# A change to a kernel

A Trainium2 kernel in raw Bass. Each change is traced through the code before it is run; then its result is given, and at the end why.

## The inputs

From the reference program:

~~~python
kernel_name = 'mk_xattn_ffn_d2_seqx_r8_1f18a5'
~~~

The reference program's inputs, by name, type and shape:

~~~text
x: float32 [8, 128, 128]
ctx_768: float32 [8, 128, 96]
L0_xattn_Wq: float32 [128, 128]
L0_xattn_bq: float32 [128]
L0_xattn_Wkv: float32 [256, 96]
L0_xattn_bkv: float32 [256]
L0_xattn_Wo: float32 [128, 128]
L0_xattn_bo: float32 [128]
L0_ffn_router_w: float32 [8, 128]
L0_ffn_expert_fc: float32 [8, 128, 512]
L0_ffn_expert_proj: float32 [8, 128, 512]
L1_xattn_Wq: float32 [128, 128]
L1_xattn_bq: float32 [128]
L1_xattn_Wk: float32 [96, 128]
L1_xattn_bk: float32 [128]
L1_xattn_Wv: float32 [96, 128]
L1_xattn_bv: float32 [128]
L1_xattn_Wo: float32 [128, 128]
L1_xattn_bo: float32 [128]
L1_ffn_Wg: float32 [128, 8]
L1_ffn_bg: float32 [8]
L1_ffn_W1: float32 [8, 128, 256]
L1_ffn_b1: float32 [8, 256]
L1_ffn_W2: float32 [8, 256, 128]
L1_ffn_b2: float32 [8, 128]
~~~

## The kernel

This version passes the check below. Parts that the changes do not touch are left out, as marked.

~~~python
import concourse.bass as bass
from concourse import mybir
from contextlib import ExitStack
import math
B, L, D = 8, 128, 128
M, DC = 128, 96
H, DH = 16, 8
E = 8
F0, F1 = 4 * D, 2 * D
N = B * L
P = 128
C0, C1 = F0 // P, F1 // P
HB = B // 2
HT = (N // 2 + E * (P - 1)) // P
TILES = 2 * HT
XS_PARTS = [(0, 2), (2, 6), (6, HT)]
SCALE = float(DH) ** -0.5
CLAMP = 10000.0 / SCALE
TEMP = 5.0
LAG = 4
YR = 6
VLAG = LAG + 1
STEPS = 2 * B + LAG + 3
PTR = 8
TRR = 4
FLOOR = 2.0 ** -96
FLOOR_SHIFT = -CLAMP + 96 * math.log(2.0) / SCALE
GATE_EPS = 1e-9
LN_EPS = 1e-5
A_COLS = dict(wk=512, wv=128, bk=4, bv=1, bq=4, wq=512)
R_COLS = dict(wo0=128, bo0=128, rw=8, wk=512, wv=128, wq=512, bq=4, bk=4, bv=1, wo1=128, bo1=128,
              wg=8, bg=8)
A_FIRST = 512 + 128 + 4 + 1
def columns(sizes):
    at, out = 0, {}
    for name, n in sizes.items():
        out[name] = (at, at + n)
        at += n
    return out, at
A_AT, A_N = columns(A_COLS)
R_AT, R_N = columns(R_COLS)
def build(nc, x_in, ctx_in, wa_in, wr_in, fc_in, proj_in, w1_in, w2_in, b2_in, out):
    fp32, bf16, i32 = mybir.dt.float32, mybir.dt.bfloat16, mybir.dt.int32
    ALU, ACT, AX = mybir.AluOpType, mybir.ActivationFunctionType, mybir.AxisListType.X
    AXY = mybir.AxisListType.XY
    slots_x = [nc.dram_tensor(f"slots_x{h}", (HT * P, D + 1), fp32, kind="Internal").ap() for h in range(2)]
    moe_y = [nc.dram_tensor(f"moe_y{h}", (HB * L + HT * P, D), fp32, kind="Internal").ap() for h in range(2)]
    ctx = ExitStack()
    with ctx:
        def sb(name, shape, dt=fp32):
            return ctx.enter_context(nc.sbuf_tensor(name, shape, dt))
        def sem(name):
            return ctx.enter_context(nc.semaphore(name))
# ... lines 54 to 56 left out
        before = sb("before", [P, P], bf16)
# ... lines 58 to 71 left out
        def wcol(layer, name):
            if layer == 0 and name in A_AT:
                lo, hi = A_AT[name]
                return wa[:, lo:hi]
            lo, hi = R_AT[name + str(layer) if name in ("wo", "bo") else name]
            return wr[:, lo:hi]
        xr = sb("xr", [P, B, D])
# ... lines 79 to 84 left out
        work2 = sb("work2", [P, 2048])
        mx = sb("mx", [P, B, H])
        mT = sb("mT", [H, TRR, L])
        PT = sb("PT", [P, PTR, 512])
# ... lines 89 to 91 left out
        OT = sb("OT", [P, B, L])
# ... lines 93 to 134 left out
        ps = ctx.enter_context(nc.psum_tensor("ps", [P, 8, 512], fp32))
# ... lines 136 to 141 left out
        dve_chain, act_chain, pool_chain = sem("dve_chain"), sem("act_chain"), sem("pool_chain")
        ln_var, ln_rstd, ln_norm, ln_tr, ln_xT = (sem(n) for n in ("ln_var", "ln_rstd", "ln_norm", "ln_tr", "ln_xT"))
        bo_added = sem("bo_added")
        k_ps, k_sb, v_ps, v_sb, q_ps, q_sb = (sem(n) for n in ("k_ps", "k_sb", "v_ps", "v_sb", "q_ps", "q_sb"))
        guard_in, guard_cnt, guard_tot, nan_known, ot_guarded = (
            sem(n) for n in ("guard_in", "guard_cnt", "guard_tot", "nan_known", "ot_guarded"))
        s_ps, s_top, top_clip, m_ps, m_sb = (sem(n) for n in ("s_ps", "s_top", "top_clip", "m_ps", "m_sb"))
        t_row = [sem(f"t_row{i}") for i in range(TRR)]
        st_ps, p_clamp = sem("st_ps"), sem("p_clamp")
        o_ps, o_sb, t_ps, att_sb, a_ps, ot_sb, y_ps = (
            sem(n) for n in ("o_ps", "o_sb", "t_ps", "att_sb", "a_ps", "ot_sb", "y_ps"))
        lg_ps, oh_rdy, cum_ps, slot_rdy, eid_rdy = (
            sem(n) for n in ("lg_ps", "oh_rdy", "cum_ps", "slot_rdy", "eid_rdy"))
        xsT_ps, xsT_sb, fc_rdy, h_ps, h_relu, h_sq, yt_ps, yt_sb = (
            sem(n) for n in ("xsT_ps", "xsT_sb", "fc_rdy", "h_ps", "h_relu", "h_sq", "yt_ps", "yt_sb"))
        lg1_ps, lg1_sub, lg1_exp, gates_rdy, gT_ps, gT_sb, b2_ps, b2_added = (
            sem(n) for n in ("lg1_ps", "lg1_sub", "lg1_exp", "gates_rdy", "gT_ps", "gT_sb", "b2_ps", "b2_added"))
        up_ps, hT_rdy, dn_ps, x_exp = (sem(n) for n in ("up_ps", "hT_rdy", "dn_ps", "x_exp"))
        s_out = sem("s_out")
        xs_in = [[sem(f"xs_in{h}_{i}") for i in range(len(XS_PARTS))] for h in range(2)]
        b_done = sem("b_done")
        y_out = [[sem(f"y_out{h}_{i}") for i in range(YR)] for h in range(2)]
        tok_rdy, tok_base = sem("tok_rdy"), sem("tok_base")
        gathered = [sem(f"gathered{h}") for h in range(2)]
        CONSTS = 6
        SB = lambda l, j: 4 * B * l + j + 1
        BB = lambda l, b: l * B + b + 1
        y_bank = lambda layer, half: (2, 1 if layer == 0 else 7)[half]
        o_step = lambda b: VLAG + 2 * b + (3 if VLAG % 2 and 2 * b + 8 <= 2 * B else 2)
        Q_STEP = {4: (4,), 5: (5,), 6: (6, 7)}
        QS = lambda layer, i: 4 * layer + i
        FLIP = 2 * (1 - LAG % 2)
        K_BANK = [[0, 1, 2, 3, 4, 5, 6, 3], [0, 2, 1, 2, 3, 4, 5, 6]]
        S_BANK = lambda layer, j: j if layer == 1 and j < 6 else j % 3
        Q_BANK = [[5, 6, 7, 3], [2, 6, 7, 0]]
        V_BANK = [[5, 6], [7, 6]]
        LN_BANK = [[4, 4], [1, 2], [0, None], [0, 6]]
        LG_BANK = (1, 7)
        GT_BANK = (6, 7)
        UP_BANK = ((3, 4), (5, 0))
        DN_BANK = (1, 2)
        ROUTE = 0
        H_BANK, XT_BANK, Y_BANK = (3, 4), 5, 1
        RING = [{}, {}]
        for layer in range(2):
            for n in range(STEPS):
                m = n - LAG
                if layer == 1 and n == 8:
                    for i in range(4, 8):
                        RING[1]["q", i] = len(RING[1])
                if 0 <= m < 2 * B:
                    RING[layer]["st", 2 * m] = len(RING[layer])
                if 0 <= m < 2 * B:
                    RING[layer]["st", 2 * m + 1] = len(RING[layer])
                if layer == 0:
                    for i in Q_STEP.get(n, ()):
                        RING[0]["q", i] = len(RING[0])
                if layer == 1 and n == 7:
                    RING[1]["ln"] = len(RING[1])
                if layer == 1 and n == 10:
                    RING[1]["guard"] = len(RING[1])
        ring_at = lambda layer, what: 3 + RING[layer][what] % 3
        ring_no = lambda layer, what: len(RING[0]) * layer + RING[layer][what] + 1
        XT_NO = lambda k, half: 2 * k + half + 1 - (k == 3)
        block = ctx.enter_context(nc.Block())
        @block.sync
        def _(sp):
# ... lines 209 to 220 left out
            def shift_rows(layer):
                for b in range(B):
                    sp.wait_ge(m_sb, BB(layer, b))
                    sp.dma_start(q4[DH:P:32, :, L * b:L * b + L], mT[:, b % TRR, :]).then_inc(t_row[b % TRR], 16)
                    if layer == 1 and b >= 1:
                        expert_weights(b - 1)
            def expert_weights(e):
                sp.dma_start(w1[:, e, :], w1_in[:, e, :]).then_inc(s_w12[e], 16)
                sp.dma_start(w2[:, e], w2_in[:, e]).then_inc(s_w12[e], 16)
            shift_rows(0)
            def slots_in(h):
                sp.wait_ge(scattered[h], 16 * HB)
                for i, (lo, hi) in enumerate(XS_PARTS):
                    sp.dma_start(xs[:, HT * h + lo:HT * h + hi, :],
                                 slots_x[h].rearrange("(t p) d -> p t d", p=P)[:, lo:hi, :]).then_inc(xs_in[h][i], 16)
            def outputs_in(h):
                for i in range(YR):
                    sp.wait_ge(y_out[h][i], 16 * ((HT + YR - 1 - i) // YR))
                sp.dma_start(yg[:, HB * h:HB * h + HB, :],
                             moe_y[h][0:HB * L, :].rearrange("(b p) d -> p b d", p=P)).then_inc(gathered[h], 16)
# ... lines 241 to 254 left out
        def _(pool):
            count = [0]
            def link(ins):
                count[0] += 1
                ins.then_inc(pool_chain, 1)
                pool.wait_ge(pool_chain, count[0])
# ... lines 261 to 279 left out
            def rsqrt(k, half):
                pool.wait_ge(ln_var, 2 * k + half + 1)
                sl = slice(4 * half, 4 * half + 4)
                nc.gpsimd.tensor_tensor(rstd[:, sl], ve[:, sl], minus_half[:, sl], ALU.pow).then_inc(ln_rstd, 1)
            def add_bo(layer, half):
                pool.wait_ge(s_wr, 16)
                pool.wait_ge(ln_norm, 4 * layer + half + 1)
                sl = slice(4 * half, 4 * half + 4)
                nc.gpsimd.tensor_tensor(xr[:, sl, :], xr[:, sl, :],
                                        wcol(layer, "bo").unsqueeze(1).to_broadcast([P, 4, D]),
                                        ALU.add).then_inc(bo_added, 1)
# ... lines 291 to 295 left out
            def scatter(b):
                pool.indirect_dma_start(slots_x[b // HB], bass.IndirectOffsetOnAxis(slot_i[:, b:b + 1], 0),
                                        xn[:, b, :], None).then_inc(scattered[b // HB], 16)
            def outputs(t):
                h = t // HT
                pool.wait_ge(yt_sb, t + 1)
                if t % HT == 0:
                    pool.wait_ge(tok_rdy, h + 1)
                pool.indirect_dma_start(moe_y[h], bass.IndirectOffsetOnAxis(tok_i[:, t:t + 1], 0),
                                        ys[:, t % YR, :], None).then_inc(y_out[h][t % HT % YR], 16)
            pool.wait_ge(s_zero, 32)
            pool.wait_ge(slot_rdy, 1)
# ... lines 308 to 320 left out
            for j in range(4 * B):
# ... lines 322 to 329 left out
                pool.wait_ge(b_done, ring_no(1, ("st", j)))
                nc.gpsimd.tensor_scalar(PT[:, j % PTR, :], PT[:, j % PTR, :], 1.0, FLOOR, ALU.min, ALU.max).then_inc(p_clamp, 1)
            rsqrt(3, 1)
        @block.scalar
        def _(act):
            act.dma_start(xr[:], x_in.rearrange("(b t) d -> t b d", t=L)).then_inc(s_x, 16)
            count = [0]
            def link(ins):
                count[0] += 1
                ins.then_inc(act_chain, 1)
                act.wait_ge(act_chain, count[0])
            def ln_evac(k, half):
                act.wait_ge(ln_tr, 2 * k + half + 1)
                if k == 1 and half == 0:
                    act.wait_ge(q_ps, 8)
                if k == 2:
                    act.wait_ge(lg_ps, half + 1)
                if k == 3 and half == 0:
                    act.wait_ge(q_ps, 16)
                nc.scalar.activation(xT[:, 512 * half:512 * half + 512], ps[:, LN_BANK[k][half], :],
                                     ACT.Copy).then_inc(ln_xT, 1)
            def ln_evac_ring():
                act.wait_ge(ln_tr, 6)
                act.wait_ge(lg_ps, 2)
                nc.scalar.activation(xT[:, 512:1024], ps[:, ring_at(1, "ln"), :], ACT.Copy).then_inc(b_done, 1)
            def keys_evac(layer, i):
                act.wait_ge(k_ps, 8 * layer + i + 1)
                half, k = divmod(i, 4)
                nc.scalar.activation(k4[:, k, 512 * half:512 * half + 512], ps[:, K_BANK[layer][i], :], ACT.Identity,
                                     bias=bk4[:, layer, k:k + 1],
                                     accum_out=qk_sums[:, i:i + 1] if layer else None).then_inc(k_sb, 1)
            def values_evac(half):
                act.wait_ge(v_ps, 2 + half + 1)
# ... lines 363 to 368 left out
            def queries_evac(layer, i):
                act.wait_ge(q_ps, 8 * layer + i + 1)
                half, k = divmod(i, 4)
                nc.scalar.activation(q4[:, k, 512 * half:512 * half + 512], ps[:, Q_BANK[layer][i], :], ACT.Identity,
                                     bias=wcol(layer, "bq")[:, k:k + 1],
                                     accum_out=qk_sums[:, 8 + i:9 + i] if layer else None).then_inc(q_sb, 1)
            def queries_evac_ring(layer, i):
                act.wait_ge(q_ps, 8 * layer + i + 1)
                nc.scalar.activation(q4[:, i % 4, 512:1024], ps[:, ring_at(layer, ("q", i)), :], ACT.Identity,
                                     bias=wcol(layer, "bq")[:, i % 4:i % 4 + 1],
                                     accum_out=qk_sums[:, 8 + i:9 + i] if layer else None).then_inc(b_done, 1)
            def guard_evac():
                act.wait_ge(guard_tot, 1)
                nc.scalar.activation(gsb[:], ps[:, ring_at(1, "guard"), 0:B + 1], ACT.Copy).then_inc(b_done, 1)
            def attention(layer):
                def exp(j):
                    act.wait_ge(st_ps, SB(layer, j))
                    if SB(layer, j) > PTR:
                        act.wait_ge(o_ps, SB(layer, j) - PTR)
                    nc.scalar.activation(PT[:, j % PTR, :], ps[:, ring_at(layer, ("st", j)), :], ACT.Exp,
                                         scale=SCALE).then_inc(b_done, 1)
                def top_evac(b):
                    act.wait_ge(m_ps, BB(layer, b))
                    if BB(layer, b) > TRR:
                        act.wait_ge(t_row[b % TRR], 16 * ((BB(layer, b) - 1) // TRR))
                    nc.scalar.activation(mT[:, b % TRR, :], ps[0:H, 7, 384:512], ACT.Copy).then_inc(m_sb, 1)
                def o_evac(b):
                    act.wait_ge(o_ps, SB(layer, 4 * b + 3))
                    if layer * B + b >= 2:
                        act.wait_ge(t_ps, layer * B + b - 1)
                    nc.scalar.activation(osb[:, b % 2, :], ps[:, 6, 0:256], ACT.Copy).then_inc(o_sb, 1)
                for n in range(STEPS):
                    m = n - LAG
                    if layer == 1 and n == 8:
                        for i in range(4, 8):
                            queries_evac_ring(1, i)
                    if 0 <= m < 2 * B:
                        exp(2 * m)
                    if n % 2 == 0 and 2 <= n <= 2 * B:
                        top_evac(n // 2 - 1)
                    if 0 <= m < 2 * B:
                        exp(2 * m + 1)
                    if layer == 0 and n < 2:
                        keys_evac(0, 4 + 2 * n)
                        keys_evac(0, 5 + 2 * n)
                    if layer == 0 and n == 2:
                        ln_evac(0, 1)
                    if layer == 0:
                        for i in Q_STEP.get(n, ()):
                            queries_evac_ring(0, i)
                    if layer == 1 and n == 7:
                        ln_evac_ring()
                    if layer == 1 and n == 10:
                        guard_evac()
                    b, last = divmod(n - VLAG, 2)
                    if last and 0 <= b < B:
                        o_evac(b)
                    if layer == 0 and n == 17:
                        ln_evac(1, 0)
                    if layer == 0 and n == 16:
                        keys_evac(1, 0)
                    if layer == 0 and 18 <= n <= 20:
                        keys_evac(1, n - 17)
                    if layer == 1 and n == 19:
                        ln_evac(3, 0)
                    if layer == 1 and n == 21:
                        gate_exp(0)
            def gate_exp(half):
                act.wait_ge(lg1_sub, half + 1)
                sl = slice(4 * half, 4 * half + 4)
                nc.scalar.activation(pr[:, sl, :], lg[:, sl, :], ACT.Exp, scale=1.0 / TEMP).then_inc(lg1_exp, 1)
            act.wait_ge(s_wa, 16)
            act.wait_ge(dve_const, 1)
            for i in range(4):
                keys_evac(0, i)
            ln_evac(0, 0)
            for i in range(4):
                queries_evac(0, i)
            attention(0)
            def fc_copy(t):
                expert = act.value_load(eid[0:1, t:t + 1], min_val=0, max_val=E - 1)
                if t >= 2:
                    act.wait_ge(h_ps, t - 1)
                nc.scalar.activation(fcb[:, t % 2, :], fc[:, bass.ds(expert, 1), :].rearrange("p a f -> p (a f)"),
                                     ACT.Copy).then_inc(fc_rdy, 1)
# ... lines 454 to 479 left out
            def gates_evac(half):
                act.wait_ge(gT_ps, half + 1)
                nc.scalar.activation(gT[:, 4 * half:4 * half + 4, :].rearrange("p b l -> p (b l)"),
                                     ps[0:E, GT_BANK[half], :], ACT.Copy).then_inc(gT_sb, 1)
# ... lines 484 to 501 left out
        def _(dve):
            count = [0]
            def link(ins):
                count[0] += 1
                ins.then_inc(dve_chain, 1)
                dve.wait_ge(dve_chain, count[0])
            def ln_stats(k, half):
# ... lines 509 to 515 left out
                link(ins)
                nc.vector.tensor_scalar(ve[:, sl], mv[:, sl, 1], LN_EPS, None, ALU.add).then_inc(ln_var, 1)
            def ln_normalise(k, half):
                dve.wait_ge(ln_rstd, 2 * k + half + 1)
                if k == 2:
                    dve.wait_ge(scattered[half], 16 * HB)
                if k in (1, 3):
                    dve.wait_ge(ln_tr, 2 * k - 1 + half)
                for b in range(4 * half, 4 * half + 4):
                    ins = nc.vector.tensor_scalar(xn[:, b, 0:D], xr[:, b, :], mv[:, b, 0:1], rstd[:, b:b + 1],
                                                  ALU.subtract, ALU.mult)
                ins.then_inc(ln_norm, 1)
            def v_evac(half):
                dve.wait_ge(v_ps, half + 1)
                src = ps[:, V_BANK[0][half], :].rearrange("p (q g x) -> p q g x", g=4, x=16)
                dst = vaug[:].rearrange("p b (c j g) x -> p (b c) j g x", c=2, j=2)
                for j in range(2):
                    ins = nc.vector.tensor_copy(dst[:, 8 * half:8 * half + 8, j, :, 8 * j:8 * j + 8],
                                                src[:, :, :, 8 * j:8 * j + 8])
                ins.then_inc(v_sb, 1)
            def attention(layer):
                def tops(j):
                    dve.wait_ge(s_ps, SB(layer, j))
                    b, g = divmod(j, 4)
                    nc.vector.tensor_reduce(mx[:, b, 4 * g:4 * g + 4], ps[:, S_BANK(layer, j), :].rearrange("p (k m) -> p k m", m=M),
                                            axis=AX, op=ALU.max).then_inc(s_top, 1)
                def clip_tops(b):
                    dve.wait_ge(s_top, SB(layer, 4 * b + 3))
                    link(nc.vector.tensor_scalar(mx[:, b, :], mx[:, b, :], -CLAMP, CLAMP, ALU.max, ALU.min))
                    nc.vector.tensor_scalar(mx[:, b, :], mx[:, b, :], FLOOR_SHIFT, None, ALU.max).then_inc(top_clip, 1)
                def norm(b):
                    dve.wait_ge(t_ps, BB(layer, b))
                    t = ps[:, 7, 0:256].rearrange("p (q x) -> p q x", x=32)
                    link(nc.vector.reciprocal(rc[:, b % 2, :].rearrange("p (q j) -> p q j", j=2), t[:, :, 16:18]))
                    if layer * B + b >= 2:
                        dve.wait_ge(a_ps, layer * B + b - 1)
                    nc.vector.tensor_tensor(
                        att[:, b % 2, :].rearrange("p (q j d) -> p q j d", j=2, d=DH),
                        t[:, :, 0:16].rearrange("p q (j d) -> p q j d", d=DH),
                        rc[:, b % 2, :].rearrange("p (q j) -> p q j", j=2).unsqueeze(3).to_broadcast([P, 8, 2, DH]),
                        ALU.mult).then_inc(att_sb, 1)
                def ot(b):
                    dve.wait_ge(a_ps, BB(layer, b))
                    ins = nc.vector.tensor_scalar(OT[:, b, :], ps[:, 7, 256:384], wcol(layer, "bv"), None, ALU.add)
                    ins.then_inc(ot_sb, 1)
                def guarded(half):
                    dve.wait_ge(ot_sb, BB(1, 4 * half + 3))
                    sl = slice(4 * half, 4 * half + 4)
                    nc.vector.copy_predicated(OT[:, sl, :], nan_any[:, 0:1].unsqueeze(2).to_broadcast([P, 4, L]),
                                              vmean[:, sl].unsqueeze(2).to_broadcast([P, 4, L])).then_inc(ot_guarded, 1)
                def add_and_stats(half):
                    dve.wait_ge(y_ps, 2 * layer + half + 1)
                    dve.wait_ge(bo_added, 2 * layer + half + 1)
                    sl = slice(4 * half, 4 * half + 4)
                    link(nc.vector.tensor_tensor(xr[:, sl, :], ps[:, y_bank(layer, half), :].rearrange("p (b d) -> p b d", b=4),
                                                 xr[:, sl, :], ALU.add))
                    ln_stats(2 * layer + 1, half)
                for n in range(STEPS):
                    if n < 2 * B:
                        tops(2 * n)
                        tops(2 * n + 1)
                    if layer == 0 and n in (2, 3):
                        v_evac(n - 2)
                    if layer == 1 and n == 3:
                        moe_add(1)
                        ln_stats(2, 1)
                    if layer == 1 and n == 6:
                        ln_normalise(2, 1)
                    if layer == 1 and n == 9:
                        guard_count()
                    if layer == 1 and n == 11:
                        guard_means()
                    b, odd = divmod(n, 2)
                    if layer == 1 and odd and b < B:
                        clip_tops(b)
                    if n == 16:
                        add_and_stats(0)
                    if layer == 0 and n == 17:
                        ln_normalise(1, 0)
                    if layer == 0 and n == 19:
                        choose(0)
                    for b in range(B):
                        if n == o_step(b) + 1:
                            ot(b)
                    for b in range(B):
                        if n == o_step(b):
                            norm(b)
                    if layer == 1 and n in (15, 22):
                        guarded(n // 16)
                    if layer == 0 and n == 20:
                        place(0)
                    if layer == 0 and n == 22:
                        place_experts(0)
                    if layer == 1 and n == 17:
                        ln_normalise(3, 0)
                    if layer == 1 and n == 20:
                        gate_logits(0)
                if layer == 1:
                    gate_probs(0)
                    gate_tops(0)
                    gate_values(0)
                add_and_stats(1)
                if layer == 0:
                    ln_normalise(1, 1)
            def guard_count():
                dve.wait_ge(b_done, ring_no(1, ("q", 7)))
                link(nc.vector.tensor_tensor(tn2[:], qk_sums[:], qk_sums[:], ALU.not_equal))
                nc.vector.tensor_reduce(nan_rows[:], tn2[:], axis=AX, op=ALU.add).then_inc(guard_cnt, 1)
            def guard_means():
                dve.wait_ge(b_done, ring_no(1, "guard"))
                nc.vector.tensor_scalar(vmean[:], gsb[:, 0:B], 1.0 / M, wcol(1, "bv"), ALU.mult, ALU.add).then_inc(nan_known, 1)
                nc.vector.tensor_scalar(nan_any[:], gsb[:, B:B + 1], 0.5, None, ALU.is_gt).then_inc(nan_known, 1)
                dve.wait_ge(nan_known, 2)
            def tokens(h):
                for i in range(len(XS_PARTS)):
                    dve.wait_ge(xs_in[h][i], 16)
                nc.vector.tensor_copy(tok_i[:, HT * h:HT * h + HT], xs[:, HT * h:HT * h + HT, D]).then_inc(tok_rdy, 1)
            def moe_add(h):
                dve.wait_ge(gathered[h], 16)
                sl = slice(HB * h, HB * h + HB)
                link(nc.vector.tensor_tensor(xr[:, sl, :], xr[:, sl, :], yg[:, sl, :], ALU.add))
            def first_max(src, top, onehot, bs=slice(0, B)):
                n = bs.stop - bs.start
                link(nc.vector.tensor_reduce(top[:, bs], src[:, bs, :], axis=AX, op=ALU.max))
                link(nc.vector.tensor_tensor(eq[:, bs, :], src[:, bs, :], top[:, bs].unsqueeze(2).to_broadcast([P, n, E]), ALU.is_equal))
                link(nc.vector.tensor_tensor(eq[:, bs, :], eq[:, bs, :], rank_down[:].unsqueeze(1).to_broadcast([P, n, E]), ALU.mult))
                link(nc.vector.tensor_reduce(lgm[:, bs], eq[:, bs, :], axis=AX, op=ALU.max))
                return nc.vector.tensor_tensor(onehot[:, bs, :], eq[:, bs, :], lgm[:, bs].unsqueeze(2).to_broadcast([P, n, E]), ALU.is_equal)
            def gate_logits(half):
                sl = slice(4 * half, 4 * half + 4)
                dve.wait_ge(lg1_ps, half + 1)
                link(nc.vector.tensor_tensor(lg[:, sl, :], ps[:, LG_BANK[half], 0:32].rearrange("p (b e) -> p b e", e=E),
                                             wcol(1, "bg").unsqueeze(1).to_broadcast([P, 4, E]), ALU.add))
                link(nc.vector.tensor_reduce(m1[:, sl], lg[:, sl, :], axis=AX, op=ALU.max))
                nc.vector.tensor_tensor(lg[:, sl, :], lg[:, sl, :], m1[:, sl].unsqueeze(2).to_broadcast([P, 4, E]),
                                        ALU.subtract).then_inc(lg1_sub, 1)
            def gate_probs(half):
                sl = slice(4 * half, 4 * half + 4)
                dve.wait_ge(lg1_exp, half + 1)
                link(nc.vector.tensor_reduce(gsum[:, sl], pr[:, sl, :], axis=AX, op=ALU.add))
                link(nc.vector.reciprocal(gsum[:, sl], gsum[:, sl]))
                link(nc.vector.tensor_tensor(pr[:, sl, :], pr[:, sl, :], gsum[:, sl].unsqueeze(2).to_broadcast([P, 4, E]), ALU.mult))
            def gate_tops(half):
                sl = slice(4 * half, 4 * half + 4)
                link(first_max(pr, m1, oh2, sl))
                link(nc.vector.scalar_tensor_tensor(p2[:, sl, :], oh2[:, sl, :], -2.0, pr[:, sl, :], ALU.mult, ALU.add))
                link(first_max(p2, m2, gates, sl))
            def gate_values(half):
# ... lines 664 to 666 left out
                link(nc.vector.tensor_tensor(gsum[:, sl], m1[:, sl], m2[:, sl], ALU.add))
                link(nc.vector.tensor_scalar(gsum[:, sl], gsum[:, sl], GATE_EPS, None, ALU.add))
                link(nc.vector.reciprocal(gsum[:, sl], gsum[:, sl]))
                nc.vector.tensor_tensor(gates[:, sl, :], gates[:, sl, :], gsum[:, sl].unsqueeze(2).to_broadcast([P, 4, E]),
                                        ALU.mult).then_inc(gates_rdy, 1)
            def choose(h):
                bs = slice(HB * h, HB * h + HB)
                dve.wait_ge(lg_ps, h + 1)
                link(nc.vector.tensor_copy(lg[:, bs, :], ps[:, ROUTE, 0:E * HB].rearrange("p (b e) -> p b e", e=E)))
                first_max(lg, m1, oh, bs).then_inc(oh_rdy, 1)
            def place_tiles_of_experts(h):
                dve.wait_ge(cum_ps, h + 1)
                link(nc.vector.tensor_scalar(tiles_i[:, h, :], ps[:, ROUTE, 96:104], float(P - 1), None, ALU.add))
                link(nc.vector.tensor_scalar(tiles_i[:, h, :], tiles_i[:, h, :], 7, None, ALU.logical_shift_right))
                link(nc.vector.tensor_copy(tiles_f[:, h, :], tiles_i[:, h, :]))
                link(nc.vector.tensor_tensor(upsel[:, h], upto[:], tiles_f[:, h, :].unsqueeze(1).to_broadcast([P, E, E]), ALU.mult))
            def place_bases(h):
                link(nc.vector.tensor_reduce(ends[:, h, :], upsel[:, h], axis=AX, op=ALU.add))
                link(nc.vector.tensor_tensor(base[:, h, :], ends[:, h, :], tiles_f[:, h, :], ALU.subtract))
                link(nc.vector.tensor_scalar(base[:, h, :], base[:, h, :], float(P), None, ALU.mult))
            def place_slots(h):
                bs = slice(HB * h, HB * h + HB)
                link(nc.vector.tensor_tensor(oh2[:, bs, :], ps[:, ROUTE, 64:96].rearrange("p (b e) -> p b e", e=E),
                                             base[:, h, :].unsqueeze(1).to_broadcast([P, HB, E]), ALU.add))
                link(nc.vector.tensor_tensor(oh2[:, bs, :], oh2[:, bs, :], oh[:, bs, :], ALU.mult))
                link(nc.vector.tensor_reduce(slot_f[:, bs], oh2[:, bs, :], axis=AX, op=ALU.add))
                nc.vector.tensor_copy(slot_i[:, bs], slot_f[:, bs]).then_inc(slot_rdy, 1)
            def place_experts(h):
                link(nc.vector.tensor_tensor(cmp[:, h], ends[:, h, :].unsqueeze(1).to_broadcast([P, HT, E]),
                                             tile_no[:].unsqueeze(2).to_broadcast([P, HT, E]), ALU.is_le))
                ts = slice(HT * h, HT * h + HT)
                link(nc.vector.tensor_reduce(eid_f[:, ts], cmp[:, h], axis=AX, op=ALU.add))
                nc.vector.tensor_scalar(eid[:, ts], eid_f[:, ts], float(E - 1), None, ALU.min).then_inc(eid_rdy, 1)
            def place(h):
                place_tiles_of_experts(h)
                place_bases(h)
                place_slots(h)
# ... lines 704 to 709 left out
            dve.wait_ge(s_wa, 16)
            nc.vector.tensor_scalar(bk4[:, 0, :], wcol(0, "bk"), shift_row[:, 0:1], None, ALU.subtract).then_inc(dve_const, 1)
            dve.wait_ge(s_x, 16)
            ln_stats(0, 0)
# ... lines 714 to 720 left out
            dve.wait_ge(s_wr, 16)
            nc.vector.tensor_scalar(bk4[:, 1, :], wcol(1, "bk"), shift_row[:, 0:1], None, ALU.subtract).then_inc(dve_const, 1)
            attention(0)
            def xsT_evac(t):
                dve.wait_ge(xsT_ps, t + 1)
                if t >= 2:
                    dve.wait_ge(h_ps, t - 1)
                nc.vector.tensor_copy(xsT[:, t % 2, :], ps[:, XT_BANK, 0:P]).then_inc(xsT_sb, 1)
            def y_evac(t):
                dve.wait_ge(yt_ps, t + 1)
                if t >= YR:
                    h, at = divmod(t - YR, HT)
                    dve.wait_ge(y_out[h][at % YR], 16 * (at // YR + 1))
                nc.vector.tensor_copy(ys[:, t % YR, :], ps[:, Y_BANK, 0:D]).then_inc(yt_sb, 1)
            xsT_evac(0)
# ... lines 736 to 763 left out
            for idx in range(2 * E):
                half, e = divmod(idx, E)
                dve.wait_ge(gates_rdy, half + 1)
                dve.wait_ge(dn_ps, idx + 1)
# ... lines 768 to 791 left out
        def _(pe):
            mm = nc.tensor.matmul
            def k_proj(layer, i):
                half, k = divmod(i, 4)
                mm(ps[:, K_BANK[layer][i], :], wcol(layer, "wk")[0:DC, P * k:P * k + P],
                   ctxT[:, 512 * half:512 * half + 512], start=True, stop=True).then_inc(k_ps, 1)
            def v_proj(layer, half):
                for i in range(4):
                    b = 4 * half + i
                    ins = mm(ps[:, V_BANK[layer][half], 128 * i:128 * i + 128], ctxT[:, M * b:M * b + M],
                             wcol(layer, "wv")[0:DC, :], start=True, stop=True)
                ins.then_inc(v_ps, 1)
            def ln_transpose(k, half):
                pe.wait_ge(ln_norm, 2 * k + half + 1)
                for i in range(4):
                    ins = nc.tensor.transpose(ps[:, LN_BANK[k][half], 128 * i:128 * i + 128], xn[:, 4 * half + i, 0:D], ident[:])
                ins.then_inc(ln_tr, 1)
            def q_proj(layer, i):
                half, k = divmod(i, 4)
                if k == 0:
                    pe.wait_ge(ln_xT, 4 * layer + half + 1)
                mm(ps[:, Q_BANK[layer][i], :], wcol(layer, "wq")[:, P * k:P * k + P], xT[:, 512 * half:512 * half + 512],
                   start=True, stop=True).then_inc(q_ps, 1)
            def second_half(layer, n):
                if layer == 0 and n == 0:
                    pe.wait_ge(ln_xT, 1)
                    k_proj(0, 4)
                    pe.wait_ge(q_sb, 1)
                    k_proj(0, 5)
                if layer == 0 and n == 1:
                    pe.wait_ge(q_sb, 2)
                    k_proj(0, 6)
                    pe.wait_ge(q_sb, 4)
                    k_proj(0, 7)
                if layer == 0 and n == 2:
                    pe.wait_ge(k_sb, 5)
                    ln_transpose(0, 1)
                    pe.wait_ge(k_sb, 6)
                    v_proj(0, 0)
                if layer == 0 and n == 3:
                    pe.wait_ge(k_sb, 7)
                    v_proj(0, 1)
                if layer == 0:
                    for i in Q_STEP.get(n, ()):
                        query(0, i)
                if layer == 1 and n == 7:
                    pe.wait_ge(b_done, ring_no(1, "ln") - 3)
                    pe.wait_ge(ln_norm, 6)
                    for i in range(4):
                        ins = nc.tensor.transpose(ps[:, ring_at(1, "ln"), 128 * i:128 * i + 128], xn[:, 4 + i, 0:D], ident[:])
                    ins.then_inc(ln_tr, 1)
            def query(layer, i):
                pe.wait_ge(b_done, ring_no(layer, ("q", i)) - 3)
                mm(ps[:, ring_at(layer, ("q", i)), :], wcol(layer, "wq")[:, P * (i - 4):P * (i - 4) + P], xT[:, 512:1024],
                   start=True, stop=True).then_inc(q_ps, 1)
            def second_queries():
                pe.wait_ge(b_done, ring_no(1, "ln"))
                for i in range(4, 8):
                    query(1, i)
            def attention(layer):
                def scores(n):
                    b, u = divmod(n, 2)
                    if u == 0 and b % 4 == 0:
                        pe.wait_ge(k_sb, 8 * layer + b + 4)
                        if b == 4:
                            pe.wait_ge(b_done, ring_no(layer, ("q", 7)))
                        else:
                            pe.wait_ge(q_sb, QS(layer, 4))
                    if layer == 1 and n == 3:
                        pe.wait_ge(s_top, SB(layer, 1))
                    elif n >= (4 if layer else 1):
                        pe.wait_ge(s_top, SB(layer, 2 * n - 2))
                def scores_t(m):
                    b, u = divmod(m, 2)
                    if m == 0 and layer == 0:
                        pe.wait_ge(k_sb, 8)
                        pe.wait_ge(ln_xT, 2)
                        pe.wait_ge(v_sb, 1)
                    if u == 0:
                        pe.wait_ge(t_row[b % TRR], 16 * ((BB(layer, b) - 1) // TRR + 1))
                    if ring_no(layer, ("st", 2 * m + 1)) > 3:
                        pe.wait_ge(b_done, ring_no(layer, ("st", 2 * m + 1)) - 3)
                def score(n, i, k):
                    b, u = divmod(n, 2)
                    r = 32 * (2 * u + i)
                    ins = mm(ps[:, S_BANK(layer, 2 * n + i), P * k:P * k + P], q4[r:r + 32, k, L * b:L * b + L],
                             k4[r:r + 32, k, M * b:M * b + M], start=True, stop=True, tile_position=(r, 0))
                    if k == 3:
                        ins.then_inc(s_ps, 1)
                def score_t(m, i, k):
                    b, u = divmod(m, 2)
                    r = 32 * ((2 * u + i) ^ FLIP)
                    ins = mm(ps[:, ring_at(layer, ("st", 2 * m + i)), P * k:P * k + P], k4[r:r + 32, k, M * b:M * b + M],
                             q4[r:r + 32, k, L * b:L * b + L], start=True, stop=True, tile_position=(r, 0))
                    if k == 3:
                        ins.then_inc(st_ps, 1)
                def top_transpose(b):
                    if layer == 0:
                        pe.wait_ge(s_top, SB(layer, 4 * b + 3))
                    else:
                        pe.wait_ge(top_clip, b + 1)
                    at = b - 4
                    if b == 0:
                        pe.wait_ge(q_sb, QS(layer, 3))
                    if at >= 0:
                        pe.wait_ge(ot_sb, BB(layer, at))
                    elif b > 0:
                        pe.wait_ge(m_sb, BB(layer, b - 1))
                    nc.tensor.transpose(ps[0:H, 7, 384:512], mx[:, b, :], ident[:]).then_inc(m_ps, 1)
                def values(j):
                    b, at = divmod(j, 4)
                    g = at ^ FLIP
                    c, first = g // 2, g % 2 == 0
                    if layer == 0:
                        pe.wait_ge(b_done, ring_no(0, ("st", j)))
                    else:
                        pe.wait_ge(p_clamp, j + 1)
                    if at == 0:
                        if b % 4 == 0:
                            pe.wait_ge(v_sb, 2 * layer + 2)
                        if b > 0:
                            pe.wait_ge(o_sb, BB(layer, b - 1))
                    for k in range(4):
                        ins = mm(ps[32 * k:32 * k + 32, 6, 128 * c:128 * c + 128], vaug[:, b, 4 * g + k, :],
                                 PT[:, j % PTR, 128 * k:128 * k + 128], start=first, stop=not first,
                                 tile_position=(0, 32 * k))
                    ins.then_inc(o_ps, 1)
                def o_transpose(b):
                    pe.wait_ge(o_sb, BB(layer, b))
                    pe.wait_ge(m_sb, BB(layer, min(b + 3, B - 1)))
                    if b > 0:
                        pe.wait_ge(ot_sb, BB(layer, b - 1))
                    for c in range(2):
                        ins = nc.tensor.transpose(ps[:, 7, 128 * c:128 * c + 128], osb[:, b % 2, 128 * c:128 * c + 128], ident[:])
                    ins.then_inc(t_ps, 1)
                def a_transpose(b):
                    pe.wait_ge(att_sb, BB(layer, b))
                    nc.tensor.transpose(ps[:, 7, 256:384], att[:, b % 2, :], ident[:]).then_inc(a_ps, 1)
                def out_proj(half):
                    pe.wait_ge(s_wr, 16)
                    pe.wait_ge(s_top, SB(layer, 4 * B - 3 + half))
                    if layer == 0 and half == 1:
                        pe.wait_ge(k_sb, 11)
                    if layer == 0:
                        pe.wait_ge(ot_sb, BB(0, 4 * half + 3))
                    else:
                        pe.wait_ge(ot_guarded, half + 1)
                    for i in range(4):
                        ins = mm(ps[:, y_bank(layer, half), 128 * i:128 * i + 128], OT[:, 4 * half + i, :], wcol(layer, "wo"),
                                 start=True, stop=True)
                    ins.then_inc(y_ps, 1)
                for n in range(STEPS):
                    m = n - LAG
                    if layer == 1 and n == 8:
                        second_queries()
                    if n < 2 * B:
                        scores(n)
                    if 0 <= m < 2 * B:
                        scores_t(m)
                    for k in range(4):
                        for i in range(2):
                            if n < 2 * B:
                                score(n, i, k)
                        for i in range(2):
                            if 0 <= m < 2 * B:
                                score_t(m, i, k)
                    if layer == 1 and n == 10:
                        pe.wait_ge(b_done, ring_no(1, "guard") - 3)
                        pe.wait_ge(guard_in, 1)
                        pe.wait_ge(guard_cnt, 1)
                        mm(ps[:, ring_at(1, "guard"), 0:B], wcol(1, "wv")[0:DC, :], ctxsum[:], start=True, stop=True)
                        mm(ps[:, ring_at(1, "guard"), B:B + 1], ones[:], nan_rows[:], start=True, stop=True).then_inc(guard_tot, 1)
                    for b in range(B):
                        if n == o_step(b) + 1:
                            a_transpose(b)
                    if n % 2 == 0 and 2 <= n <= 2 * B:
                        top_transpose(n // 2 - 1)
                    second_half(layer, n)
                    if n == 16:
                        out_proj(0)
                    if 0 <= n - VLAG < 2 * B:
                        values(2 * (n - VLAG))
                        values(2 * (n - VLAG) + 1)
                    for b in range(B):
                        if n == o_step(b):
                            o_transpose(b)
                    if layer == 0 and n == 16:
                        pe.wait_ge(s_top, SB(0, 4 * B - 1))
                        k_proj(1, 0)
                    if layer == 0 and n == 17:
                        ln_transpose(1, 0)
                        k_proj(1, 1)
                    if layer == 0 and n == 18:
                        router(0)
                        k_proj(1, 2)
                    if layer == 0 and n == 19:
                        pe.wait_ge(k_sb, 10)
                        k_proj(1, 3)
                        ranks(0)
                    if layer == 1 and n == 18:
                        pe.wait_ge(s_top, SB(1, 4 * B - 2))
                        ln_transpose(3, 0)
                    if layer == 1 and n == 20:
                        pe.wait_ge(s_top, SB(1, 4 * B - 1))
                        gate_scores(0)
                    if layer == 1 and n == 21:
                        expert_up(0)
                    if layer == 1 and n == 22:
                        expert_up(1)
                out_proj(1)
            def gate_scores(half):
                pe.wait_ge(ln_xT, XT_NO(3, half))
                for i in range(4):
                    b = 4 * half + i
                    ins = mm(ps[:, LG_BANK[half], E * i:E * i + E], xT[:, L * b:L * b + L], wcol(1, "wg"), start=True, stop=True)
                ins.then_inc(lg1_ps, 1)
            def expert_up(idx):
                half, e = divmod(idx, E)
                if idx == 0:
                    pe.wait_ge(b_done, ring_no(1, ("st", 4 * B - 1)))
# ... lines 1012 to 1030 left out
            def gates_transpose(half):
                pe.wait_ge(gates_rdy, half + 1)
                for i in range(4):
                    ins = nc.tensor.transpose(ps[0:E, GT_BANK[half], L * i:L * i + L], gates[:, 4 * half + i, :], ident[:])
                ins.then_inc(gT_ps, 1)
            def gated_b2(half):
                pe.wait_ge(gT_sb, half + 1)
                pe.wait_ge(s_b2, 16)
                for i in range(4):
                    ins = mm(ps[:, GT_BANK[half], D * i:D * i + D], gT[:, 4 * half + i, :], b2[:], start=True, stop=True)
                ins.then_inc(b2_ps, 1)
# ... lines 1042 to 1143 left out
_OUT = (8, 128, 128)
def kernel(**inputs):
    import numpy as np
    import concourse.bacc as bacc
    from concourse.bass_utils import run_bass_kernel_spmd
    def get(name):
        return np.asarray(inputs[name])
    def rows(a):
        out = np.zeros((P, a.shape[1]), a.dtype)
        out[:a.shape[0]] = a
        return out
    def spaced(a):
        out = np.zeros((a.shape[0], 4, 4, 32), a.dtype)
        out[..., 0:DH] = a.reshape(a.shape[0], 4, 4, DH)
        return out.reshape(a.shape[0], 512)
    def bias4(a):
        out = np.zeros((4, 32, 4), a.dtype)
        out[:, 0:DH, :] = a.reshape(4, 4, DH).transpose(1, 2, 0)
        return out.reshape(P, 4)
    def spread(a):
        return np.broadcast_to(a[None, :], (P, a.shape[0]))
    vperm = np.array([DH * (4 * k + 2 * c + j) + d for c in range(2) for k in range(4) for j in range(2) for d in range(DH)])
    kv = get("L0_xattn_Wkv").reshape(H, 2, DH, DC)
    bkv = get("L0_xattn_bkv").reshape(H, 2, DH)
    layer0 = dict(
        wk=spaced(rows(kv[:, 0].reshape(D, DC).T)), wv=rows(kv[:, 1].reshape(D, DC)[vperm].T),
        wq=spaced(get("L0_xattn_Wq").T), bq=bias4(get("L0_xattn_bq")),
        bk=bias4(bkv[:, 0].reshape(D)), bv=bkv[:, 1].reshape(D)[vperm][:, None])
    rest = dict(
        wo0=get("L0_xattn_Wo").T[vperm], bo0=spread(get("L0_xattn_bo")), rw=get("L0_ffn_router_w").T,
        wk=spaced(rows(get("L1_xattn_Wk"))), wv=rows(get("L1_xattn_Wv")[:, vperm]), wq=spaced(get("L1_xattn_Wq")),
        bq=bias4(get("L1_xattn_bq")),
        bk=bias4(get("L1_xattn_bk")), bv=get("L1_xattn_bv")[vperm][:, None],
        wo1=get("L1_xattn_Wo")[vperm], bo1=spread(get("L1_xattn_bo")), wg=get("L1_ffn_Wg"), bg=spread(get("L1_ffn_bg")))
    arrays = dict(
        x=get("x").reshape(N, D),
        ctxT=get("ctx_768").reshape(B * M, DC).T,
        wa=np.concatenate([layer0[n] for n in A_COLS], axis=1),
        wr=np.concatenate([rest[n] for n in R_COLS], axis=1),
        fc=get("L0_ffn_expert_fc").transpose(1, 0, 2),
        proj=get("L0_ffn_expert_proj").reshape(E, D, C0, P).transpose(3, 0, 2, 1),
        w1=np.concatenate([get("L1_ffn_W1"), get("L1_ffn_b1").reshape(E, C1, P).transpose(0, 2, 1)], axis=2).transpose(1, 0, 2),
        w2=get("L1_ffn_W2").reshape(E, C1, P, D).transpose(2, 0, 1, 3),
        b2=get("L1_ffn_b2"))
    nc = bacc.Bacc("TRN2", target_bir_lowering=False, num_devices=1)
    in_map, args = {}, []
    for name, a in arrays.items():
        in_map["in_" + name] = np.ascontiguousarray(a)
        args.append(nc.dram_tensor("in_" + name, in_map["in_" + name].shape, mybir.dt.from_np(in_map["in_" + name].dtype), kind="ExternalInput").ap())
    out = nc.dram_tensor("out", (N, D), mybir.dt.float32, kind="ExternalOutput").ap()
# ... lines 1194 to 1197 left out
~~~

## The check

Each version is built for the chip and then run in the instruction-level simulator with its race detector on. The run must end, and the outputs must be finite and agree with the reference within bounds. A version can fail by a data race, a semaphore race, a deadlock, NaN or inf, wrong values, a read of memory that it has not written, or a refusal by the build. The simulator fills memory that was never written with NaN and refuses most reads of bytes that still belong to an earlier tile.

## Change 1, to the kernel above

~~~diff
--- before.py
+++ after.py
@@ -19,7 +19,6 @@
 TEMP = 5.0
 LAG = 4
 YR = 6
-VLAG = LAG + 1
 STEPS = 2 * B + LAG + 3
 PTR = 8
 TRR = 4
@@ -167,7 +166,14 @@
         SB = lambda l, j: 4 * B * l + j + 1
         BB = lambda l, b: l * B + b + 1
         y_bank = lambda layer, half: (2, 1 if layer == 0 else 7)[half]
-        o_step = lambda b: VLAG + 2 * b + (3 if VLAG % 2 and 2 * b + 8 <= 2 * B else 2)
+        VALUE_UNITS = {2 * b + 7: (2 * b, 2 * b + 1) for b in range(5)}
+        VALUE_UNITS.update({16: (10, 11), 17: (12,), 18: (13,), 19: (14,), 20: (15,)})
+        O_DONE = {2 * b + 7: b for b in range(5)}
+        O_DONE.update({16: 5, 18: 6, 20: 7})
+        O_T = {2 * b + 8: b for b in range(5)}
+        O_T.update({17: 5, 19: 6, 21: 7})
+        A_T = {10: 0, 12: 1, 14: 2, 15: 3, 17: 4, 18: 5, 20: 6, 22: 7}
+        grouped = lambda n: n % 2 == 0 and n <= 2 * B
         Q_STEP = {4: (4,), 5: (5,), 6: (6, 7)}
         QS = lambda layer, i: 4 * layer + i
         FLIP = 2 * (1 - LAG % 2)
@@ -420,9 +426,8 @@
                         ln_evac_ring()
                     if layer == 1 and n == 10:
                         guard_evac()
-                    b, last = divmod(n - VLAG, 2)
-                    if last and 0 <= b < B:
-                        o_evac(b)
+                    if n in O_DONE:
+                        o_evac(O_DONE[n])
                     if layer == 0 and n == 17:
                         ln_evac(1, 0)
                     if layer == 0 and n == 16:
@@ -541,10 +546,11 @@
                                             axis=AX, op=ALU.max).then_inc(s_top, 1)
                 def clip_tops(b):
                     dve.wait_ge(s_top, SB(layer, 4 * b + 3))
-                    link(nc.vector.tensor_scalar(mx[:, b, :], mx[:, b, :], -CLAMP, CLAMP, ALU.max, ALU.min))
-                    nc.vector.tensor_scalar(mx[:, b, :], mx[:, b, :], FLOOR_SHIFT, None, ALU.max).then_inc(top_clip, 1)
-                def norm(b):
+                    nc.vector.tensor_scalar(mx[:, b, :], mx[:, b, :], CLAMP, FLOOR_SHIFT, ALU.min, ALU.max).then_inc(top_clip, 1)
+                def norm(n, b):
                     dve.wait_ge(t_ps, BB(layer, b))
+                    if grouped(n):
+                        dve.wait_ge(m_ps, BB(layer, n // 2 - 1))
                     t = ps[:, 7, 0:256].rearrange("p (q x) -> p q x", x=32)
                     link(nc.vector.reciprocal(rc[:, b % 2, :].rearrange("p (q j) -> p q j", j=2), t[:, :, 16:18]))
                     if layer * B + b >= 2:
@@ -554,8 +560,10 @@
                         t[:, :, 0:16].rearrange("p q (j d) -> p q j d", d=DH),
                         rc[:, b % 2, :].rearrange("p (q j) -> p q j", j=2).unsqueeze(3).to_broadcast([P, 8, 2, DH]),
                         ALU.mult).then_inc(att_sb, 1)
-                def ot(b):
+                def ot(n, b):
                     dve.wait_ge(a_ps, BB(layer, b))
+                    if grouped(n):
+                        dve.wait_ge(m_ps, BB(layer, n // 2 - 1))
                     ins = nc.vector.tensor_scalar(OT[:, b, :], ps[:, 7, 256:384], wcol(layer, "bv"), None, ALU.add)
                     ins.then_inc(ot_sb, 1)
                 def guarded(half):
@@ -594,12 +602,10 @@
                         ln_normalise(1, 0)
                     if layer == 0 and n == 19:
                         choose(0)
-                    for b in range(B):
-                        if n == o_step(b) + 1:
-                            ot(b)
-                    for b in range(B):
-                        if n == o_step(b):
-                            norm(b)
+                    if n in A_T:
+                        ot(n, A_T[n])
+                    if n in O_T:
+                        norm(n, O_T[n])
                     if layer == 1 and n in (15, 22):
                         guarded(n // 16)
                     if layer == 0 and n == 20:
@@ -890,13 +896,12 @@
                         pe.wait_ge(s_top, SB(layer, 4 * b + 3))
                     else:
                         pe.wait_ge(top_clip, b + 1)
-                    at = b - 4
                     if b == 0:
                         pe.wait_ge(q_sb, QS(layer, 3))
-                    if at >= 0:
-                        pe.wait_ge(ot_sb, BB(layer, at))
-                    elif b > 0:
+                    else:
                         pe.wait_ge(m_sb, BB(layer, b - 1))
+                    if b == B - 1:
+                        pe.wait_ge(ot_sb, BB(layer, 3))
                     nc.tensor.transpose(ps[0:H, 7, 384:512], mx[:, b, :], ident[:]).then_inc(m_ps, 1)
                 def values(j):
                     b, at = divmod(j, 4)
@@ -916,16 +921,23 @@
                                  PT[:, j % PTR, 128 * k:128 * k + 128], start=first, stop=not first,
                                  tile_position=(0, 32 * k))
                     ins.then_inc(o_ps, 1)
-                def o_transpose(b):
+                def o_transpose(n, b):
                     pe.wait_ge(o_sb, BB(layer, b))
-                    pe.wait_ge(m_sb, BB(layer, min(b + 3, B - 1)))
-                    if b > 0:
+                    if grouped(n):
+                        pe.wait_ge(m_sb, BB(layer, n // 2 - 2))
+                        if n == 2 * B:
+                            pe.wait_ge(ot_sb, BB(layer, 3))
+                    else:
                         pe.wait_ge(ot_sb, BB(layer, b - 1))
                     for c in range(2):
                         ins = nc.tensor.transpose(ps[:, 7, 128 * c:128 * c + 128], osb[:, b % 2, 128 * c:128 * c + 128], ident[:])
                     ins.then_inc(t_ps, 1)
-                def a_transpose(b):
+                def a_transpose(n, b):
                     pe.wait_ge(att_sb, BB(layer, b))
+                    if n <= 17:
+                        pe.wait_ge(m_sb, BB(layer, min((n - 1) // 2 - 1, B - 1)))
+                        if b > 0:
+                            pe.wait_ge(ot_sb, BB(layer, b - 1))
                     nc.tensor.transpose(ps[:, 7, 256:384], att[:, b % 2, :], ident[:]).then_inc(a_ps, 1)
                 def out_proj(half):
                     pe.wait_ge(s_wr, 16)
@@ -961,20 +973,20 @@
                         pe.wait_ge(guard_cnt, 1)
                         mm(ps[:, ring_at(1, "guard"), 0:B], wcol(1, "wv")[0:DC, :], ctxsum[:], start=True, stop=True)
                         mm(ps[:, ring_at(1, "guard"), B:B + 1], ones[:], nan_rows[:], start=True, stop=True).then_inc(guard_tot, 1)
-                    for b in range(B):
-                        if n == o_step(b) + 1:
-                            a_transpose(b)
+                    if n in A_T:
+                        a_transpose(n, A_T[n])
+                    if n in O_T and grouped(n):
+                        o_transpose(n, O_T[n])
                     if n % 2 == 0 and 2 <= n <= 2 * B:
                         top_transpose(n // 2 - 1)
                     second_half(layer, n)
                     if n == 16:
                         out_proj(0)
-                    if 0 <= n - VLAG < 2 * B:
-                        values(2 * (n - VLAG))
-                        values(2 * (n - VLAG) + 1)
-                    for b in range(B):
-                        if n == o_step(b):
-                            o_transpose(b)
+                    for u in VALUE_UNITS.get(n, ()):
+                        values(2 * u)
+                        values(2 * u + 1)
+                    if n in O_T and not grouped(n):
+                        o_transpose(n, O_T[n])
                     if layer == 0 and n == 16:
                         pe.wait_ge(s_top, SB(0, 4 * B - 1))
                         k_proj(1, 0)
~~~

### Trace

1. The hunks, in order.
- Header: `VLAG` removed.
- Tables: `VALUE_UNITS`, `O_DONE`, `O_T`, `A_T`, `grouped` replace `o_step`.
- ScalarE: `o_evac` placed by `O_DONE` (bank 6, `osb`, `o_sb`).
- VectorE: `clip_tops` becomes one instruction (`mx`, `top_clip`); `norm` and `ot` gain an `m_ps` wait on grouped steps (bank 7); call sites use the tables.
- TensorE: `top_transpose`, `o_transpose`, `a_transpose` get other waits (`m_sb`, `ot_sb`); all three write bank 7. Values are moved (`PT`, bank 6), and even-step `o_transpose` moves ahead of `top_transpose`.

2. Table coverage. STEPS = 16+4+3 = 23, so n runs 0..22. `VALUE_UNITS` has 7:(0,1), 9:(2,3), 11:(4,5), 13:(6,7), 15:(8,9), 16:(10,11), then 17..20 with 12..15. Every unit appears once and in order, so `o_ps` still counts j+1. `O_T` is 8,10,12,14,16,17,19,21 and `A_T` is 10,12,14,15,17,18,20,22: eight batches each, increasing. Removed names: the printed uses of `VLAG` and `o_step` all go with the diff.

3. Can the later values starve the eight `PT` slots? Unit m is exponentiated at n = m+4, and needs unit m-4 consumed (`o_ps` wait of SB-8). Unit 4 at n=8 needs unit 0, issued at 7. Unit 5 at 9 needs unit 1, also 7. Unit 10 at 14 needs unit 6, at 13. Unit 12 at 16 needs unit 8, at 15. Unit 15 at 19 needs unit 11, at 16. In the other direction, units 10 and 11 at 16 need exps from 14 and 15, and unit 15 at 20 needs the exp from 19. In layer 1 the values wait `p_clamp`, j+1, after the same exp. No cycle appears.

4. Bank 6 and `osb`. `values` with at==0 waits `o_sb` of b-1. b=1 at 9 follows `o_evac(0)` at 7; b=5 at 16 follows `o_evac(4)` at 15; b=6 at 17 follows `o_evac(5)` at 16; b=7 at 19 follows `o_evac(6)` at 18. `o_evac(b)` needs `t_ps` of b-2: b=2 at 11 has transpose 0 at 8; b=5 at 16 has transpose 3 at 14; b=7 at 20 has transpose 5 at 17. The start flag still falls on the first instruction of each column pair, and one pair finishes before the other begins, so a cleared zero region harms no open sum.

5. Bank 7, first grouped steps. At n=8 TensorE issues `o_transpose(8,0)`, waiting `o_sb` and `m_sb` of 8//2-2 = 2, so `top_evac(2)` has finished reading. Then `top_transpose(3)` waits `m_sb` of 2. Could `norm(0)` read while the top transpose still writes the bank? `norm` has `dve.wait_ge(m_ps, BB(layer, 3))`; closed. At n=10 `a_transpose(10,0)` waits `att_sb` of 0 and `m_sb` of (9//2)-1 = 3, both readers of step 8. `o_transpose(10,1)` follows on the same queue, then `top_transpose(4)`. Readers `ot(0)` and `norm(1)` wait `m_ps` of 4, the last write. The Trainium skill's tensor engine page says MATMULs complete in program order, so `m_ps` also covers the two transposes before it; `a_ps` and `t_ps` are waited on as well.

6. Middle: n=12 and n=14. At 12, `a_transpose(1)` waits `att_sb` 1, `m_sb` 4, `ot_sb` 0: all readers of step 10. At 14, `a_transpose(2)` waits `att_sb` 2, `m_sb` 5, `ot_sb` 1. The weaker `o_transpose` waits are covered because the a-transpose precedes them on TensorE.

7. Changeover. At n=15 `a_transpose(3)` waits `att_sb` 3, `m_sb` min(6,7)=6, `ot_sb` 2; `ot(3)` is not grouped and waits `a_ps`. At n=16 there is no a-transpose, so does anything protect `ot(3)`? `if n == 2 * B: pe.wait_ge(ot_sb, BB(layer, 3))` does, and `m_sb` 6 is waited on. `norm(4)` waits `m_ps` 7. At 17 `a_transpose(4)` waits `att_sb` 4, `m_sb` 7, `ot_sb` 3; `o_transpose(5)` waits `ot_sb` 4, which VectorE issues before `norm(5)`.

8. Tail. At 18 and later `a_transpose` has only `att_sb`. The preceding `o_transpose(5)` already waited `ot_sb` 4, `m_sb` 7 was met at 17, and `att_sb` 5 ends `norm(5)`. The same holds for 6 at 20 and 7 at 22. In layer 1 the second `out_proj` writes bank 7 after `ot_guarded` 2, hence after `ot(7)`.

9. Do the new VectorE waits on `m_ps` close a loop? `top_transpose(3)` needs `s_top` of j=15 or `top_clip` 4, both from VectorE step 7, before `norm(0)` at 8. TensorE step 9 scores need tops of step 8, issued before `norm(0)`. At 10, `a_transpose(0)` needs `norm(0)`, which needs only step 8 of TensorE. At 16, `add_and_stats(0)` stands before `norm(4)` and needs `out_proj(0)`, whose layer 1 guard is `guarded(0)` at 15, after `ot(3)` in the same step. ScalarE `top_evac` needs `m_ps` of its own step; the `o_sb` in front comes from an earlier step. No cycle. `router`, `ranks`, `expert_up` and the left-out pool lines keep their places and are not judged.

10. `clip_tops`: -CLAMP is about -28284 and FLOOR_SHIFT about -28096, so the final maximum subsumes the dropped one. For finite values min(CLAMP) then max(FLOOR_SHIFT) is identical. It is one in-place `tensor_scalar` with two immediates, legal in SBUF; `link` keeps its own count, so removing one instruction leaves `dve_chain` consistent. `top_clip` still rises once per b.

11. ScalarE against VectorE on bank 7. On a grouped step `top_evac` (partitions 0..15) and `norm`/`ot` both start after `m_ps`, with nothing between them. Formerly these were serialised. They are reads of disjoint columns, 384:512 against 0:384, so no bytes conflict and values cannot change by order. The Trainium skill's PSUM page does say that read against read in one bank and quadrant collides on silicon. Whether the simulator's detector counts two reads is not shown by any line; this stays an open risk, and the only one.

12. `rc` and `att` reuse: `norm(b)` waits `a_ps` of b-2 before writing `att`; b=2 at 12 has a-transpose 0 at 10. For `rc`, `t_ps` b follows a TensorE wait on `att_sb` of b-2. `mT` reuse keeps its `t_row` wait.

13. Weighing: every write into bank 7 is ordered after earlier readers, and every reader after the grouped writes. The riskiest new access is `norm`/`ot` beside `top_transpose` in bank 7, closed by `dve.wait_ge(m_ps, BB(layer, n // 2 - 1))`. The remaining doubt is the read-with-read overlap of step 11. The forecast is a pass, with a bank conflict as the likeliest alternative.

Verdict before the run: it passes the check (chance of passing: 77 in 100).

### Result

The version failed with a data race.

~~~text
PsumBankConflict: PSUM bank conflict (core 0): Activation READ(ps) and the earlier DVE READ(ps) both use PSUM bank 7, partitions 0-31, and nothing orders them: the earlier instruction is DVE instruction #56 and engine Activation is only synchronized with DVE instructions through #53.
Prior Instruction I-1388 : DVE Reciprocal wait:S[m_ps]>=4 out=[dt.float32@rc_set:[[32, 128], [1, 16]]] in=[dt.float32@ps_set+3600:[[4096, 128], [32, 8], [1, 2]]]  update:S[dve_chain]++1
Current Instruction I-438 : ACT Activation wait:S[m_ps]>=4 out=[dt.float32@mT_set+384:[[512, 16], [1, 128]]] in=[dt.float32@ps_set+3968:[[4096, 16], [1, 128]], 0, 1, 0] func=ActivationFunctionType.Copy  update:S[m_sb]++1
~~~

## Trying a fix

Step 11 found this. DVE #56 is the `reciprocal` of `norm(0)`, I-438 is `top_evac(3)`; both wait only `m_ps` 4 and read bank 7, partitions 0-31. `norm` and `ot` must wait for the evacuation, `m_sb`, which also implies `m_ps`.

~~~diff
--- before.py
+++ after.py
@@ -551,5 +551,5 @@
                     dve.wait_ge(t_ps, BB(layer, b))
                     if grouped(n):
-                        dve.wait_ge(m_ps, BB(layer, n // 2 - 1))
+                        dve.wait_ge(m_sb, BB(layer, n // 2 - 1))
                     t = ps[:, 7, 0:256].rearrange("p (q x) -> p q x", x=32)
                     link(nc.vector.reciprocal(rc[:, b % 2, :].rearrange("p (q j) -> p q j", j=2), t[:, :, 16:18]))
@@ -564,5 +564,5 @@
                     dve.wait_ge(a_ps, BB(layer, b))
                     if grouped(n):
-                        dve.wait_ge(m_ps, BB(layer, n // 2 - 1))
+                        dve.wait_ge(m_sb, BB(layer, n // 2 - 1))
                     ins = nc.vector.tensor_scalar(OT[:, b, :], ps[:, 7, 256:384], wcol(layer, "bv"), None, ALU.add)
                     ins.then_inc(ot_sb, 1)
~~~

Each grouped `norm` or `ot` now starts after `top_evac` of its step, and the next step's transposes already wait for `att_sb`, `ot_sb` and `m_sb`. The new risk is a loop: `top_evac` needs the step's `m_ps` and an `exp`, whose VectorE inputs come from earlier steps or stand before `norm`, so none appears. The merged clip and moved values in layer 1 were not reached by the failing run and keep some doubt. A pass is likely. Chance of passing: 86 in 100.

The patched version passed the check.

The run confirms that `m_sb` in both places ends the conflict and that no deadlock follows in the simulator; the patched version was not run on a chip. It cures the fault and gives up the overlap of `top_evac` with grouped `ot` and `norm`. The cause's "both wait only `m_ps` 4" is false: `norm(0)` first waits `t_ps`. At steps 10, 12 and 14 `ot` already waits ahead of `norm`; neither hunk was tested alone.

## Why change 1 failed

The rule goes by bank and quadrant, not by bytes: the Trainium skill's PSUM page counts a ScalarE read against a VectorE read there as a collision, even in disjoint columns. The passing kernel kept them apart through TensorE: `o_transpose` waited for `m_sb`, and `top_transpose` for `ot_sb`. The same page measures mostly wrong data from colliding reads, so a chip run whose two reads overlap would be harmed (this kernel on a chip: not run).

The trace in hindsight. Step 11 found the exact pair and then let it go. It reasoned that "no bytes conflict and values cannot change by order", although it cited the page that counts read against read as a collision, and that page adds that colliding reads mostly return wrong data. It also left open whether the checker counts two reads; the result does, as a data race. Two waits on the same `m_ps` value on two engines, both followed by a read of `ps` bank 7 in partitions 0-31 with nothing that orders the two reads, were enough to forecast this failure.

Step 5's "closed" holds only for the TensorE write against the VectorE read. Step 13 named that wait as the closing line, but it releases both readers together. In the passing kernel `o_transpose` at step 8 waited `m_sb` of `min(b + 3, B - 1)` after `top_transpose`, so `t_ps` could not release `norm(0)` before `top_evac(3)` was done. The patched version restores that order by a wait on VectorE.

To carry over. When a change regroups PSUM work so that readers on both ScalarE and VectorE are released after the same TensorE writes, check that something orders one reader after the other, directly or through a third engine, whenever they share a bank and quadrant, even if both only read and their columns are disjoint.
